# A change to a kernel

A Trainium2 kernel in raw Bass. Each change is traced through the code before it is run; then its result is given, and at the end why.

## The inputs

The reference program's inputs, by name, type and shape:

~~~text
x: float32 [64, 128, 384]
adj: int32 [64, 128, 128]
L0_gnn_W1: float32 [384, 384]
L0_gnn_b1: float32 [384]
L0_gnn_W2: float32 [384, 384]
L0_gnn_b2: float32 [384]
L0_gnn_W3: float32 [384, 384]
L0_gnn_b3: float32 [384]
L0_gnn_W4: float32 [384, 384]
L0_gnn_b4: float32 [384]
L0_ffn_weight_t: int8 [384, 384]
L0_ffn_bias: float32 [384]
~~~

## The kernel

This version passes the check below. Parts that the changes do not touch are left out, as marked.

~~~python
from contextlib import ExitStack
import concourse.bass as bass
from concourse import mybir
ALU = mybir.AluOpType
ACT = mybir.ActivationFunctionType
AX = mybir.AxisListType
F32 = mybir.dt.float32
F16 = mybir.dt.float16
BF16 = mybir.dt.bfloat16
I32 = mybir.dt.int32
U32 = mybir.dt.uint32
EPS = 1e-5
SCALE = 28.0
NEG = -1e9
KEEP = 3e38
ACT_SCALE = 0.02
EFF_SCALE = ACT_SCALE * 0.01
MAGIC = 1.5 * 2.0**23
XS = 16.0
PS = 4096.0
DIA, NOSELF, PRIOR = range(3)
BY_Y, BY_A, BY_V = range(3)
TINY = 1e-20
class Step:
    def __init__(self, eng, value, peeled):
        self.value = value
        self.peeled = peeled
        self.plus = {k: max(0, value + k) if peeled else value + k for k in (-2, -1, 0, 1, 2)}
        if not peeled:
            for k in self.plus:
                eng.compute_val(self.plus[k])
    def __add__(self, k):
        return self.plus[k]
    def __sub__(self, k):
        return self.plus[-k]
def build(nc, x, adj, W1, b1, W2, b2, W3, b3, W4, b4, Wq, bias, out):
    B, P, D = x.shape
    G = 4
    NG = B // G
    C = D // P
    Y2 = D + 1
    assert P == 128 and D % P == 0 and B % (2 * G) == 0 and D < 512
    with ExitStack() as ctx:
        def sb(name, shape, dt=F32):
            return ctx.enter_context(nc.sbuf_tensor(name, shape, dt))
        def sem(name):
            return ctx.enter_context(nc.semaphore(name))
        def sems(name, n):
            return [sem(f"{name}{i}") for i in range(n)]
        ps = ctx.enter_context(nc.psum_tensor("ps", [P, 8, 512], F32))
# ... lines 51 to 57 left out
        s_bank = ps[:, 3, :]
        w_in = sb("w_in", [P, 4, C, D + 1])
        wq_in = sb("wq_in", [P, C, D // 4], I32)
        wq = sb("wq", [P, C, D], BF16)
# ... lines 62 to 65 left out
        w4t = sb("w4t", [P, C, D])
        a32 = sb("a32", [P, C, D + 1])
        c32 = sb("c32", [P, D + 1])
        c_col = sb("c_col", [P, C])
        c_diag = sb("c_diag", [P, C, P])
        b3w4 = sb("b3w4", [P, D])
        y32 = sb("y32", [P, C, 2 * D])
        a_hi = sb("a_hi", [P, C, D], F16)
        a_lo = sb("a_lo", [P, C, D], F16)
        yw_hi = sb("yw_hi", [P, C, 2 * D + 2], F16)
        yw_lo = sb("yw_lo", [P, C, 2 * D + 2], F16)
        ident = sb("ident", [P, P])
        ident16 = sb("ident16", [P, P], F16)
        identb = sb("identb", [P, P], BF16)
        wmax = sb("wmax", [P, 3 * C + 2])
        wmax_all = sb("wmax_all", [P, 3 * C + 2])
        top = sb("top", [P, 3])
        pow2 = sb("pow2", [P, 3])
        rpow2 = sb("rpow2", [P, 3])
        w_scale = sb("w_scale", [P, 3])
        r_k = sb("r_k", [P, 1])
        beta_s = sb("beta_s", [P, 1])
# ... lines 88 to 123 left out
        ex = sb("ex", [P, 3, G, P])
        esum = sb("esum", [P, 3, G])
        rsum = sb("rsum", [P, 3, G])
        rr = sb("rr", [P, G])
        u = sb("u", [P, G, P])
        fexp = sb("fexp", [P, G, P])
        f2 = sb("f2", [P, G, P])
        fsum = sb("fsum", [P, G])
        rf = sb("rf", [P, G])
        fn = sb("fn", [P, G, P])
        pn = sb("pn", [P, G, P])
        f_hl = sb("f_hl", [P, 2, G, P], F16)
        ft_hl = sb("ft_hl", [P, 2, G, P], F16)
        pt_hi = sb("pt_hi", [P, G * P], F16)
        pt_lo = sb("pt_lo", [P, G * P], F16)
        gt_hi = sb("gt_hi", [P, G * P], F16)
        gt_lo = sb("gt_lo", [P, G * P], F16)
        x1 = sb("x1", [P, 2, G, D])
        st2 = sb("st2", [P, G, 6])
        mv2 = sb("mv2", [P, G, 2])
        ve2 = sb("ve2", [P, G])
        rs2 = sb("rs2", [P, G])
        mr2 = sb("mr2", [P, G])
        nm2 = sb("nm2", [P, G])
        xq = sb("xq", [P, G, D], BF16)
        xqt = sb("xqt", [P, G, C, P], BF16)
        flat_w = w_in[:].rearrange("p n c d -> p (n c d)")
        o_t = flat_w[:, 0:2 * G * D].rearrange("p (s g d) -> p s g d", s=2, g=G)
        v2 = flat_w[:, 2 * G * D:3 * G * D].rearrange("p (g d) -> p g d", g=G)
        w_loaded = sems("w_loaded", 4)
        b9_loaded = sem("b9_loaded")
        b_loaded = sem("b_loaded")
        wq_loaded = sem("wq_loaded")
        ident_zero = sem("ident_zero")
        ident_ready = sem("ident_ready")
        ident_cast = sem("ident_cast")
        wq_ready = sem("wq_ready")
        bwide_ready = sem("bwide_ready")
        prep_pe = sem("prep_pe")
        prep_sb = sem("prep_sb")
        prep_chain = sem("prep_chain")
        y_max_ready = sem("y_max_ready")
        y_max_shared = sem("y_max_shared")
        y_scale_ready = sem("y_scale_ready")
        yw_hi_ready = sem("yw_hi_ready")
        yw_ready = sem("yw_ready")
        a_max_ready = sem("a_max_ready")
        a_max_shared = sem("a_max_shared")
        v_ready = sem("v_ready")
        scales_ready = sem("scales_ready")
        a_hi_ready = sem("a_hi_ready")
        a_ready = sem("a_ready")
        b34_ready = sem("b34_ready")
        x_loaded = sems("x_loaded", 2)
        adj_loaded = sems("adj_loaded", 2)
        stored = sems("stored", 2)
        st1_done, mv1_done, ve1_done, rs1_done, mr1_done, nm1_done = (
            sem(n) for n in ("st1_done", "mv1_done", "ve1_done", "rs1_done", "mr1_done", "nm1_done"))
        xn_done = sem("xn_done")
        xb_done = sem("xb_done")
        xt_ps = sems("xt_ps", C)
        xt_hi_done = sems("xt_hi_done", C)
        xt_lo_done = sems("xt_lo_done", C)
        y_ps = sems("y_ps", 2 * G)
        y_hi_done = sems("y_hi_done", 2 * G)
        y_lo_done = sems("y_lo_done", 2 * G)
        q_ps = sems("q_ps", C)
        q_hi_done = sems("q_hi_done", C)
        q_lo_done = sems("q_lo_done", C)
        s_ps = sem("s_ps")
        keep_done = sem("keep_done")
# ... lines 195 to 200 left out
        pbias_done = sem("pbias_done")
        ex_done = sems("ex_done", 3)
        rsum_done = sem("rsum_done")
        rsum2_done = sem("rsum2_done")
# ... lines 205 to 220 left out
        gt_lo_done = sem("gt_lo_done")
        o_ps = sems("o_ps", G)
        x1_done = sems("x1_done", G)
        st2_done = sem("st2_done")
        mv2_done = sem("mv2_done")
# ... lines 226 to 229 left out
        xq_done = sem("xq_done")
        xqt_ps = sems("xqt_ps", 2)
        xqt_done = sems("xqt_done", 2)
        z_ps = sems("z_ps", G)
        x1b_done = sem("x1b_done")
        out_done = sems("out_done", G)
        x_dram = x.rearrange("(k g) n d -> k n g d", g=G)
        adj_dram = adj.rearrange("(k g) n m -> k n g m", g=G)
        out_dram = out.rearrange("(k g) n d -> k n g d", g=G)
        def steps(eng, step):
            for t in range(4):
                step(Step(eng, t, True), t % 2, t >= 1, t >= 2)
            with eng.Fori(0, (NG - 6) // 2) as i:
                for half in (0, 1):
                    step(Step(eng, 2 * i + (4 + half), False), half, True, True)
            step(Step(eng, NG - 2, True), NG % 2, True, True)
        def last(eng):
            return [Step(eng, NG + k, True) for k in (-1, 0, 1)]
        def slot_count(t, half, ahead):
            odd = (half + ahead) % 2
            if t.peeled:
                return 16 * ((t.value + ahead - odd) // 2 + 1)
            return (t.value + (ahead - odd + 2)) * 8
        block = ctx.enter_context(nc.Block())
        @block.sync
        def _(sp):
            def load(t, half, ahead):
                g, slot = t.value + ahead, (half + ahead) % 2
                sp.dma_start(x_t[:, slot], x_dram[g] if isinstance(g, int) else
                             x_dram[bass.ds(g, 1)].rearrange("k n g d -> (k n) g d")
                             ).then_inc(x_loaded[slot], 16)
                sp.dma_start(adj_t[:, slot], adj_dram[g] if isinstance(g, int) else
                             adj_dram[bass.ds(g, 1)].rearrange("k n g m -> (k n) g m")
                             ).then_inc(adj_loaded[slot], 16)
            first = Step(sp, 0, True)
            for n, w in ((3, W4), (2, W3), (1, W2), (0, W1)):
                sp.dma_start(w_in[:, n, :, 0:D], w.rearrange("(c p) d -> p c d", p=P)
                             ).then_inc(w_loaded[n], 16)
            load(first, 0, 0)
            load(first, 0, 1)
            sp.dma_start(wq_in[:], Wq.rearrange("(c p) m -> p c m", p=P)).then_inc(wq_loaded, 16)
            def step(t, half, b, c):
                if not (t.peeled and t.value + 2 >= NG):
                    sp.wait_ge(xb_done, t + 1)
                    sp.wait_ge(keep_done, t + 1)
                    sp.wait_ge(masked_done, t + 1)
                    load(t, half, 2)
                if c:
                    g = t.value - 2
                    for i in range(G):
                        sp.wait_ge(out_done[i], t - 1)
                    dst = out_dram[g] if isinstance(g, int) else \
                        out_dram[bass.ds(g, 1)].rearrange("k n g d -> (k n) g d")
                    sp.dma_start(dst, o_t[:, half]).then_inc(stored[half], 16)
            def finish():
                for g in (NG - 3, NG - 2):
                    for i in range(G):
                        sp.wait_ge(out_done[i], g + 1)
                    sp.dma_start(out_dram[g], o_t[:, g % 2]).then_inc(stored[g % 2], 16)
                for i in range(G):
                    sp.wait_ge(out_done[i], NG)
                    sp.dma_start(out_dram[NG - 1, :, i], o_t[:, 1, i]).then_inc(stored[1], 16)
                sp.wait_ge(stored[0], 16 * (NG // 2))
                sp.wait_ge(stored[1], 16 * (NG // 2 + G - 1))
            steps(sp, step)
            finish()
        @block.tensor
        def _(pe):
            def prep():
                bank = [0]
                def take():
                    i = bank[0]
                    if i >= 8:
                        pe.wait_ge(prep_sb, i - 7)
                    bank[0] += 1
                    return ps[:, i % 8, :]
                def summed(acc, width, stationary, moving):
                    for k in range(C):
                        mm = pe.matmul(acc[:, 0:width], stationary(k), moving(k),
                                       start=(k == 0), stop=(k == C - 1))
                    mm.then_inc(prep_pe, 1)
                pe.wait_ge(ident_ready, 1)
                for n in (3, 2):
                    pe.wait_ge(w_loaded[n], 16)
                    for i in range(C):
                        acc = take()
                        for k in range(C):
                            mm = pe.transpose(acc[:, P * k:P * (k + 1)],
                                              w_in[:, n, k, P * i:P * (i + 1)], ident[:])
                        mm.then_inc(prep_pe, 1)
                pe.wait_ge(b9_loaded, 16 * 3)
                pe.transpose(take()[:, 0:3 * C], b9[:], ident[0:3 * C, 0:3 * C]).then_inc(prep_pe, 1)
                pe.wait_ge(prep_sb, C)
                for i in range(C):
                    summed(take(), D, lambda k: w_in[:, 2, k, P * i:P * (i + 1)], lambda k: w4t[:, k, :])
                pe.wait_ge(w_loaded[0], 16)
                pe.wait_ge(w_loaded[1], 16)
                pe.wait_ge(prep_sb, 2 * C + 1)
                for i in range(C):
                    summed(take(), D + 1, lambda k: w_in[:, 0, k, P * i:P * (i + 1)],
                           lambda k: w_in[:, 1, k, :])
                pe.wait_ge(bwide_ready, 2)
                summed(take(), D + 1, lambda k: bwide[:, 0, k, :], lambda k: w_in[:, 1, k, :])
                pe.wait_ge(prep_sb, 2 + 3 * C)
                transposes_x(Step(pe, -1, True), False)
                summed(take(), D, lambda k: bwide[:, 1, k, :], lambda k: w4t[:, k, :])
                pe.wait_ge(prep_sb, 3 + 4 * C)
                pe.wait_ge(yw_ready, 1)
                pe.wait_ge(ident_cast, 1)
            def product(acc, pairs, opens=True, closes=True):
                for n, (st, mv) in enumerate(pairs):
                    mm = pe.matmul(acc, st, mv, start=(opens and n == 0), stop=(closes and n == len(pairs) - 1))
                return mm
            def transpose_x(chunk):
                for i in range(G):
                    mm = pe.transpose(xt_bank[chunk][:, P * i:P * (i + 1)],
                                      xn[:, i, P * chunk:P * (chunk + 1)], ident[:])
                mm.then_inc(xt_ps[chunk], 1)
            def y_unit(half, n):
                i, second = divmod(n, 2)
                lo, hi = (D, D + Y2) if second else (0, D)
                cols, rows = slice(lo, hi), slice(P * i, P * (i + 1))
                pairs = []
                for k in range(C):
                    pairs += [(xt_hi[:, half, k, rows], yw_hi[:, k, cols]),
                              (xt_hi[:, half, k, rows], yw_lo[:, k, cols]),
                              (xt_lo[:, half, k, rows], yw_hi[:, k, cols])]
                product(ring_w[n % 4][:, 0:hi - lo], pairs).then_inc(y_ps[n], 1)
            def q_unit(half, j):
                cols = slice(P * j, P * (j + 1))
                pairs = []
                for k in range(C):
                    pairs += [(a_hi[:, k, cols], xt_hi[:, half, k, :]), (a_hi[:, k, cols], xt_lo[:, half, k, :]),
                              (a_lo[:, k, cols], xt_hi[:, half, k, :])]
                product(q_bank[j], pairs).then_inc(q_ps[j], 1)
            def z_unit(i):
                product(ring_w[i][:, 0:D], [(xqt[:, i, k, :], wq[:, k, :]) for k in range(C)]
                        ).then_inc(z_ps[i], 1)
            def o_pairs(half, i):
                rows = slice(P * i, P * (i + 1))
                ys = 1 - half
                one, two = slice(0, D), slice(D, 2 * D)
                return ([(ft_hl[:, 0, i, :], y_hi[:, ys, i, one]), (ft_hl[:, 0, i, :], y_lo[:, ys, i, one]),
                         (ft_hl[:, 1, i, :], y_hi[:, ys, i, one])],
                        [(gt_hi[:, rows], y_hi[:, ys, i, two]), (gt_hi[:, rows], y_lo[:, ys, i, two]),
                         (gt_lo[:, rows], y_hi[:, ys, i, two])])
            def o_unit(half, i):
                f_pairs, pf_pairs = o_pairs(half, i)
                product(ring_w[i][:, 0:D], f_pairs + pf_pairs).then_inc(o_ps[i], 1)
            def transposes_x(t, b):
                pe.wait_ge(xn_done, t + 2)
                pe.wait_ge(ft_done, t + 0)
                transpose_x(0)
                pe.wait_ge(q_lo_done[1], t + 1)
                transpose_x(1)
                if b:
                    pe.wait_ge(gt_lo_done, t + 0)
                else:
                    pe.wait_ge(q_lo_done[0], t + 1)
                transpose_x(2)
            def quantised_t(h):
                for i in range(2):
                    for k in range(C):
                        mm = pe.transpose(u_bank[h][:, P * (C * i + k):P * (C * i + k + 1)],
                                          xq[:, 2 * h + i, P * k:P * (k + 1)], identb[:])
                mm.then_inc(xqt_ps[h], 1)
            def p_t(t, late=0):
                pe.wait_ge(pn_done, t + 0)
                for i in range(G):
                    mm = pe.transpose(pt_bank[late][:, P * i:P * (i + 1)], pn[:, i, :], ident[:])
                mm.then_inc(pt_ps, 1)
            def f_t(t, late=0):
                pe.wait_ge(f_lo_done, t + 0)
                for h in range(2):
                    for i in range(G):
                        mm = pe.transpose(ft_bank[late][:, P * (G * h + i):P * (G * h + i + 1)],
                                          f_hl[:, h, i, :], ident16[:])
                mm.then_inc(ft_ps, 1)
            def pf_t(t, late=0):
                pe.wait_ge(pt_lo_done, t + 0)
                for i in range(G):
                    rows = slice(P * i, P * (i + 1))
                    mm = product(gt_bank[late][:, rows], [
                        (f_hl[:, 0, i, :], pt_hi[:, rows]), (f_hl[:, 0, i, :], pt_lo[:, rows]),
                        (f_hl[:, 1, i, :], pt_hi[:, rows])])
                mm.then_inc(gt_ps, 1)
            def scores(t, half):
                pe.wait_ge(q_lo_done[2], t + 1)
                for i in range(G):
                    rows = slice(P * i, P * (i + 1))
                    pairs = []
                    for k in range(C):
                        pairs += [(q_hi[:, k, rows], xt_hi[:, half, k, rows]),
                                  (q_hi[:, k, rows], xt_lo[:, half, k, rows]),
                                  (q_lo[:, k, rows], xt_hi[:, half, k, rows])]
                    mm = product(s_bank[:, rows], pairs)
                mm.then_inc(s_ps, 1)
            def ys_and_q0(t, half, b, c):
                first = t.peeled and t.value == 0
# ... lines 429 to 451 left out
            def z_units(t, units):
                for n in units:
                    pe.wait_ge(xqt_done[n // 2], t - 1)
                    pe.wait_ge(y_lo_done[4 + n], t + 1)
                    z_unit(n)
            def o_units(t, half, c):
                pe.wait_ge(ft_done, t + 0)
                pe.wait_ge(gt_lo_done, t + 0)
                pe.wait_ge(y_lo_done[2 * G - 1], t + 0)
                for n in range(G):
                    if c:
                        pe.wait_ge(out_done[n], t - 1)
                    else:
                        pe.wait_ge(y_lo_done[4 + n], t + 1)
                    o_unit(half, n)
# ... lines 467 to 489 left out
            def finish():
                t, t1, t2 = last(pe)
                ys_and_q0(t, 1, True, True)
                pe.wait_ge(xqt_done[1], t - 1)
                q_unit(1, 1)
# ... lines 495 to 502 left out
                pf_t(t, 1)
                o_units(t, 1, False)
                for n in range(G):
                    if n == G // 2:
# ... lines 507 to 516 left out
                for n in range(G):
                    pe.wait_ge(out_done[n], t1 - 2)
                    product(ring_w[n][:, 0:D], o_pairs(0, n)[0], closes=False)
                pe.wait_ge(gt_lo_done, t1 + 0)
                for n in range(G):
                    product(ring_w[n][:, 0:D], o_pairs(0, n)[1], opens=False).then_inc(o_ps[n], 1)
                pe.wait_ge(xq_done, t1 - 1)
                quantised_t(0)
                quantised_t(1)
                for n in range(G):
                    pe.wait_ge(xqt_done[n // 2], t1 - 1)
                    pe.wait_ge(x1_done[n], t1 + 0)
                    z_unit(n)
                for h in range(2):
                    pe.wait_ge(xq_done, t2 - 1 + h)
                    quantised_t(h)
                    for n in (2 * h, 2 * h + 1):
                        pe.wait_ge(xqt_done[h], t2 - 1)
                        pe.wait_ge(out_done[n], t2 - 2)
                        z_unit(n)
            prep()
            steps(pe, step)
            finish()
        @block.scalar
        def _(act):
            for n, row in enumerate((b1, b2, b3)):
                act.dma_start(b9[C * n:C * (n + 1), :], row.rearrange("(c p) -> c p", p=P)
                              ).then_inc(b9_loaded, 16)
            for n, row in enumerate((b3, b4, bias)):
                act.dma_start(brow[:, n, :], row.rearrange("(a d) -> a d", a=1).to_broadcast([P, D])
                              ).then_inc(b_loaded, 16)
            def prep():
                n = [0]
                def copy(dst, last=True):
                    acc = ps[:, n[0] % 8, 0:dst.shape[-1]]
                    act.wait_ge(prep_pe, n[0] + 1)
                    n[0] += 1
                    nc.scalar.activation(dst, acc, ACT.Copy).then_inc(prep_sb, 1)
                for i in range(C):
                    copy(w4t[:, i])
                for i in range(C):
                    copy(y32[:, i, 0:D])
                act.wait_ge(w_loaded[1], 16)
                act.wait_ge(prep_pe, 2 * C + 1)
                nc.scalar.activation(w_in[:, 1, :, D], ps[:, 2 * C, C:2 * C], ACT.Copy)
                copy(bcol[:].rearrange("p n c -> p (n c)"))
                for i in range(C):
                    copy(y32[:, i, D:2 * D])
                act.wait_ge(y_scale_ready, 1)
                for i in range(C):
                    nc.scalar.activation(yw_hi[:, i, 0:2 * D], y32[:, i], ACT.Copy,
                                         scale=w_scale[:, BY_Y:BY_Y + 1]).then_inc(yw_hi_ready, 1)
                for i in range(C):
                    copy(a32[:, i])
                copy(c32[:])
                xt_high(Step(act, -1, True), 1)
                copy(b3w4[:])
                act.wait_ge(scales_ready, 1)
                nc.scalar.activation(a_hi[:], a32[:, :, 0:D], ACT.Copy,
                                     scale=w_scale[:, BY_A:BY_A + 1]).then_inc(a_hi_ready, 1)
                act.wait_ge(wq_loaded, 16)
                nc.scalar.activation(
                    wq[:].rearrange("p c d -> p (c d)"),
                    wq_in[:].rearrange("p c d -> p (c d)").bitcast(mybir.dt.int8), ACT.Copy
                    ).then_inc(wq_ready, 1)
            def bounds(t, half):
                act.wait_ge(keep_done, t + 1)
                act.wait_ge(scores_read, t + 0)
                nc.scalar.activation(bound[:, 0], keep0[:, half], ACT.Identity, bias=neg_s[:], scale=KEEP)
                nc.scalar.activation(bound[:, 1], keep1[:], ACT.Identity, bias=neg_s[:],
                                     scale=KEEP).then_inc(bound_done, 1)
            def y_high(t, half, n):
                i, second = divmod(n, 2)
                lo, hi = (D, D + Y2) if second else (0, D)
                act.wait_ge(y_ps[n], t + 1)
                nc.scalar.activation(y_hi[:, half, i, lo:hi], ring_w[n % 4][:, 0:hi - lo],
                                     ACT.Copy).then_inc(y_hi_done[n], 1)
            def exps(t, kind):
                for i in range(G):
                    ins = nc.scalar.activation(ex[:, kind, i], masked[:, kind, i], ACT.Exp,
                                               bias=ebias[:, kind, i:i + 1], scale=k_att[:],
                                               accum_out=esum[:, kind, i:i + 1])
                ins.then_inc(ex_done[kind], 1)
            def exps_att(t, kind):
                act.wait_ge(ebias_done, t + 0)
                act.wait_ge((u_done, None, pn_done)[kind and 2], t - 1)
                act.wait_ge((rsum2_done, None, rsum_done)[kind and 2], t - 1)
                exps(t, kind)
            def xt_high(t, half):
                act.wait_ge(s_ps, t + 0)
                for k in range(C):
                    act.wait_ge(xt_ps[k], t + 2)
                    nc.scalar.activation(xt_hi[:, 1 - half, k, :], xt_bank[k], ACT.Copy
                                         ).then_inc(xt_hi_done[k], 1)
            def q_high(t, j):
                act.wait_ge(q_ps[j], t + 1)
                if j == 0:
                    act.wait_ge(s_ps, t + 0)
                nc.scalar.activation(q_hi[:, j, :], q_bank[j], ACT.Identity,
                                     bias=c_s[:, j:j + 1]).then_inc(q_hi_done[j], 1)
            def exp_fused(t):
                act.wait_ge(u_done, t + 0)
                act.wait_ge(rr_done, t + 0)
                act.wait_ge(f2_done, t - 1)
                for i in range(G):
                    ins = nc.scalar.activation(fexp[:, i], u[:, i], ACT.Exp, scale=rr[:, i:i + 1])
                ins.then_inc(fexp_done, 1)
            def exp_prior(t):
                act.wait_ge(pbias_done, t + 1)
                act.wait_ge(u_done, t + 0)
                act.wait_ge(rsum2_done, t + 0)
                exps(t, PRIOR)
            def norm50(half, graphs, closes=True):
                for i in graphs:
                    ins = nc.scalar.activation(v2[:, i], x1[:, half, i], ACT.Identity,
                                               bias=nm2[:, i:i + 1], scale=rs2[:, i:i + 1])
                if closes:
                    ins.then_inc(v2_done, 1)
            def quantised_sb(t):
                act.wait_ge(z_ps[G - 1], t - 2)
                for h in range(2):
                    act.wait_ge(xqt_ps[h], t - 1)
                    nc.scalar.activation(
                        xqt[:, 2 * h:2 * h + 2].rearrange("p g c m -> p (g c m)"),
                        u_bank[h][:, 0:2 * D], ACT.Copy).then_inc(xqt_done[h], 1)
            def f_high(t):
                act.wait_ge(fn_done, t + 0)
                act.wait_ge(gt_ps, t - 1)
                act.wait_ge(ft_ps, t - 1)
                nc.scalar.activation(f_hl[:, 0], fn[:], ACT.Copy, scale=PS).then_inc(f_hi_done, 1)
            def p_t_high(t, late=0):
                act.wait_ge(pt_ps, t + 0)
                nc.scalar.activation(pt_hi[:], pt_bank[late], ACT.Copy, scale=PS).then_inc(pt_hi_done, 1)
            def f_t_sb(t, late=0):
                act.wait_ge(ft_ps, t + 0)
                act.wait_ge(o_ps[G - 1], t - 1)
                nc.scalar.activation(ft_hl[:].rearrange("p h g m -> p (h g m)"),
                                     ft_bank[late], ACT.Copy).then_inc(ft_done, 1)
            def pf_t_high(t, late=0):
                act.wait_ge(gt_ps, t + 0)
                nc.scalar.activation(gt_hi[:], gt_bank[late], ACT.Copy, scale=1.0 / PS
                                     ).then_inc(gt_hi_done, 1)
            def to_q0(t, half, b, c):
# ... lines 660 to 684 left out
            def step(t, half, b, c):
                to_q0(t, half, b, c)
                if b:
                    p_t_high(t)
                    f_t_sb(t)
                q_high(t, 1)
                if b:
                    pf_t_high(t)
                q_high(t, 2)
                xt_high(t, half)
                exp_prior(t)
            def finish():
                t, t1, t2 = last(act)
                to_q0(t, 1, True, True)
                q_high(t, 1)
                q_high(t, 2)
# ... lines 701 to 710 left out
                act.wait_ge(xq_done, t1 - 2)
                norm50(0, (0, 1), False)
                f_t_sb(t1, 1)
                pf_t_high(t1, 1)
# ... lines 715 to 723 left out
            finish()
        @block.vector
        def _(dve):
            chained = [0]
            def chain(ins):
                chained[0] += 1
                ins.then_inc(prep_chain, 1)
                dve.wait_ge(prep_chain, chained[0])
            def stats1(t, half, ahead, i):
                if i == 0:
                    dve.wait_ge(nm1_done, t + ahead)
                    dve.wait_ge(x_loaded[(half + ahead) % 2], slot_count(t, half, ahead))
                ins = nc.vector.bn_stats(st1[:, i], x_t[:, (half + ahead) % 2, i])
                if i == G - 1:
                    ins.then_inc(st1_done, 1)
            def means1(t, ahead):
                dve.wait_ge(ident_ready, 1)
                dve.wait_ge(st1_done, t + (ahead + 1))
                for i in range(G):
                    ins = nc.vector.bn_aggr(mv1[:, i], st1[:, i])
                ins.then_inc(mv1_done, 1)
            def keeps(t, half):
                dve.wait_ge(adj_loaded[half], slot_count(t, half, 0))
                dve.wait_ge(bound_done, t + 0)
                nc.vector.tensor_scalar(keep0[:, half], adj_t[:, half], 0.0, None, ALU.not_equal)
                nc.vector.tensor_scalar(keep1[:], adj_t[:, half], 1.0, None, ALU.not_equal
                                        ).then_inc(keep_done, 1)
            def prep():
                chain(nc.vector.memset(mhalf[:], -0.5))
                dve.wait_ge(ident_ready, 1)
                nc.vector.tensor_copy(ident16[:], ident[:])
                nc.vector.tensor_copy(identb[:], ident[:]).then_inc(ident_cast, 1)
                def greatest(n, src):
                    return nc.vector.tensor_reduce(wmax[:, n:n + 1], src, AX.X, ALU.max,
                                                   apply_absolute_value=True)
                for i in range(C):
                    dve.wait_ge(prep_sb, C + 1 + i)
                    greatest(i, y32[:, i, 0:D])
                dve.wait_ge(prep_sb, 2 * C + 1)
                for n, src in enumerate((0, 2)):
                    nc.vector.tensor_copy(bwide[:, n], bcol[:, src].rearrange("p (c o) -> p c o", o=1)
                                          .to_broadcast([P, C, P])).then_inc(bwide_ready, 1)
                first = Step(dve, 0, True)
                for i in range(G):
                    stats1(first, 0, 0, i)
                means1(first, 0)
                for i in range(C):
                    dve.wait_ge(prep_sb, 2 + 2 * C + i)
                    ins = greatest(C + i, y32[:, i, D:2 * D])
                ins.then_inc(y_max_ready, 1)
                def scales(lo, hi):
                    chain(nc.vector.tensor_scalar(top[:, lo:hi], top[:, lo:hi], TINY, None, ALU.max))
                    chain(nc.vector.tensor_scalar(pow2[:, lo:hi].bitcast(U32), top[:, lo:hi].bitcast(U32),
                                                  0x7F800000, None, ALU.bitwise_and))
                    chain(nc.vector.reciprocal(rpow2[:, lo:hi], pow2[:, lo:hi]))
                    return nc.vector.tensor_scalar(w_scale[:, lo:hi], rpow2[:, lo:hi], 4.0, None, ALU.mult)
                dve.wait_ge(y_max_shared, 1)
                chain(nc.vector.tensor_reduce(top[:, BY_Y:BY_Y + 1], wmax_all[:, 0:2 * C], AX.X, ALU.max))
                scales(BY_Y, BY_Y + 1).then_inc(y_scale_ready, 1)
                for i in range(C):
                    dve.wait_ge(yw_hi_ready, i + 1)
                    ins = nc.vector.scalar_tensor_tensor(
                        yw_lo[:, i, 0:2 * D], y32[:, i], w_scale[:, BY_Y:BY_Y + 1], yw_hi[:, i, 0:2 * D],
                        ALU.mult, ALU.subtract)
                ins.then_inc(yw_ready, 1)
                for i in range(C):
                    dve.wait_ge(prep_sb, 2 + 3 * C + i)
                    greatest(2 * C + i, a32[:, i, 0:D])
                greatest(3 * C + 1, a32[:, :, D])
                dve.wait_ge(prep_sb, 2 + 4 * C)
                greatest(3 * C, c32[:, 0:D]).then_inc(a_max_ready, 1)
                xt_low(Step(dve, -1, True), 1)
                dve.wait_ge(a_max_shared, 1)
                nc.vector.tensor_copy(top[:, BY_V:BY_V + 1], wmax_all[:, 3 * C + 1:3 * C + 2])
                chain(nc.vector.tensor_reduce(top[:, BY_A:BY_A + 1], wmax_all[:, 2 * C:3 * C + 1], AX.X,
                                              ALU.max))
                chain(scales(BY_A, BY_V + 1))
                pow_a, rpow_a = pow2[:, BY_A:BY_A + 1], rpow2[:, BY_A:BY_A + 1]
                scale_a, scale_v = w_scale[:, BY_A:BY_A + 1], w_scale[:, BY_V:BY_V + 1]
                chain(nc.vector.tensor_scalar(yw_hi[:, :, 2 * D], a32[:, :, D], scale_v, None, ALU.mult))
                nc.vector.scalar_tensor_tensor(yw_lo[:, :, 2 * D], a32[:, :, D], scale_v,
                                               yw_hi[:, :, 2 * D], ALU.mult, ALU.subtract
                                               ).then_inc(v_ready, 1)
                chain(nc.vector.tensor_tensor(c_diag[:], c32[:, 0:D].rearrange("p (c m) -> p c m", c=C),
                                              ident[:].rearrange("p (o m) -> p o m", o=1)
                                              .to_broadcast([P, C, P]), ALU.mult))
                chain(nc.vector.tensor_reduce(c_col[:], c_diag[:], AX.X, ALU.add))
                units = SCALE * XS * XS * 4.0
                nc.vector.tensor_scalar(r_k[:], pow2[:, BY_V:BY_V + 1], rpow_a, XS, ALU.mult, ALU.mult)
                nc.vector.tensor_scalar(k_att[:], pow_a, 1.0 / units, None, ALU.mult)
                nc.vector.tensor_scalar(k_neg[:], pow_a, -1.0 / units, None, ALU.mult)
                nc.vector.tensor_scalar(neg_s[:], rpow_a, NEG * units, None, ALU.mult)
                nc.vector.tensor_scalar(six_s[:], rpow_a, 6.0 * units, None, ALU.mult)
                nc.vector.tensor_scalar(k_out[:], pow2[:, BY_Y:BY_Y + 1], 1.0 / (4.0 * XS * PS), None, ALU.mult)
                nc.vector.tensor_scalar(beta_s[:], c32[:, D:D + 1], scale_a, XS * XS, ALU.mult, ALU.mult)
                nc.vector.tensor_scalar(c_s[:], c_col[:], scale_a, XS, ALU.mult, ALU.mult
                                        ).then_inc(scales_ready, 1)
                dve.wait_ge(prep_sb, 3 + 4 * C)
                dve.wait_ge(b_loaded, 16 * 3)
                chain(nc.vector.tensor_tensor(b34[:], b3w4[:], brow[:, 0, :], ALU.add))
                nc.vector.tensor_tensor(b34[:], b34[:], brow[:, 1, :], ALU.add).then_inc(b34_ready, 1)
                dve.wait_ge(a_hi_ready, 1)
                nc.vector.scalar_tensor_tensor(a_lo[:], a32[:, :, 0:D], scale_a, a_hi[:],
                                               ALU.mult, ALU.subtract).then_inc(a_ready, 1)
                dve.wait_ge(scales_ready, 1)
            def y_low(t, half, n):
                i, second = divmod(n, 2)
                lo, hi = (D, D + Y2) if second else (0, D)
                dve.wait_ge(y_hi_done[n], t + 1)
                nc.vector.tensor_tensor(y_lo[:, half, i, lo:hi], ring_w[n % 4][:, 0:hi - lo],
                                        y_hi[:, half, i, lo:hi], ALU.subtract).then_inc(y_lo_done[n], 1)
            def final(t, half, n):
                dve.wait_ge(z_ps[n], t - 1)
                nc.vector.scalar_tensor_tensor(o_t[:, half, n], ring_w[n][:, 0:D], EFF_SCALE,
                                               o_t[:, half, n], ALU.mult, ALU.add).then_inc(out_done[n], 1)
            def x1_rows(t, half, n):
                dve.wait_ge(o_ps[n], t + 0)
                nc.vector.scalar_tensor_tensor(x1[:, 1 - half, n], ring_w[n][:, 0:D], k_out[:],
                                               xb[:, 1 - half, n], ALU.mult, ALU.add).then_inc(x1_done[n], 1)
            def row_stats(t, prev, n, closes=False):
                dve.wait_ge(x1_done[n], t + 0)
                ins = nc.vector.bn_stats(st2[:, n], x1[:, prev, n])
                if closes:
                    ins.then_inc(st2_done, 1)
            def q_low(t, j):
                dve.wait_ge(q_hi_done[j], t + 1)
                nc.vector.scalar_tensor_tensor(q_lo[:, j, :], q_bank[j], c_s[:, j:j + 1],
                                               q_hi[:, j, :], ALU.add, ALU.subtract).then_inc(q_lo_done[j], 1)
            def xt_low(t, half):
                for k in range(C):
                    dve.wait_ge(xt_hi_done[k], t + 2)
                    nc.vector.tensor_tensor(xt_lo[:, 1 - half, k, :], xt_bank[k],
                                            xt_hi[:, 1 - half, k, :], ALU.subtract
                                            ).then_inc(xt_lo_done[k], 1)
# ... lines 858 to 883 left out
            def prior(t, half):
                dve.wait_ge(bound_done, t + 1)
                dve.wait_ge(ex_done[PRIOR], t + 0)
                nc.vector.scalar_tensor_tensor(masked[:, PRIOR], adj_t[:, half], six_s[:], bound[:, 0],
                                               ALU.mult, ALU.min).then_inc(masked_done, 1)
                dve.wait_ge(masked_done, t + 1)
                nc.vector.tensor_reduce(mx_prior[:], masked[:, PRIOR], AX.X, ALU.max
                                        ).then_inc(mx_prior_done, 1)
                dve.wait_ge(mx_prior_done, t + 1)
                nc.vector.tensor_scalar(allm[:], mx_prior[:], neg_s[:], None, ALU.is_le)
                nc.vector.tensor_scalar(ebias[:, PRIOR], mx_prior[:], k_neg[:], None, ALU.mult
                                        ).then_inc(pbias_done, 1)
            def clip(graphs):
                lo, hi = graphs
                nc.vector.tensor_scalar(v2[:, lo:hi], v2[:, lo:hi], 127.0, -128.0, ALU.min, ALU.max
                                        ).then_inc(vc_done, 1)
            def quantise(graphs):
                lo, hi = graphs
                nc.vector.tensor_scalar(xq[:, lo:hi], v2[:, lo:hi], MAGIC, -MAGIC, ALU.add, ALU.add
                                        ).then_inc(xq_done, 1)
            def sums_dia_prior(t):
                dve.wait_ge(ex_done[DIA], t + 0)
                dve.wait_ge(ex_done[PRIOR], t + 0)
                dve.wait_ge(fexp_done, t - 1)
                nc.vector.reciprocal(rsum[:, DIA], esum[:, DIA])
                nc.vector.reciprocal(rsum[:, PRIOR], esum[:, PRIOR]).then_inc(rsum2_done, 1)
            def sums_product(t):
                dve.wait_ge(rsum2_done, t + 0)
                nc.vector.tensor_tensor(rr[:], rsum[:, DIA], rsum[:, PRIOR], ALU.mult).then_inc(rr_done, 1)
            def sums_noself(t):
                dve.wait_ge(ex_done[NOSELF], t + 0)
                dve.wait_ge(pn_done, t - 1)
                nc.vector.reciprocal(rsum[:, NOSELF], esum[:, NOSELF]).then_inc(rsum_done, 1)
            def fusion(t, prev):
                dve.wait_ge(fexp_done, t + 0)
                dve.wait_ge(fn_done, t - 1)
                for i in range(G):
                    ins = nc.vector.scalar_tensor_tensor(f2[:, i], keep0[:, prev, i], allm[:, i:i + 1],
                                                         fexp[:, i], ALU.max, ALU.mult,
                                                         accum_out=fsum[:, i:i + 1])
                ins.then_inc(f2_done, 1)
                dve.wait_ge(f2_done, t + 0)
                nc.vector.reciprocal(rf[:], fsum[:]).then_inc(rf_done, 1)
            def f_low(t):
                dve.wait_ge(f_hi_done, t + 0)
                nc.vector.scalar_tensor_tensor(f_hl[:, 1], fn[:], PS, f_hl[:, 0], ALU.mult,
                                               ALU.subtract).then_inc(f_lo_done, 1)
            def p_t_low(t, late=0):
                dve.wait_ge(pt_hi_done, t + 0)
                nc.vector.scalar_tensor_tensor(pt_lo[:], pt_bank[late], PS, pt_hi[:], ALU.mult,
                                               ALU.subtract).then_inc(pt_lo_done, 1)
            def pf_t_low(t, late=0):
                dve.wait_ge(gt_hi_done, t + 0)
                nc.vector.scalar_tensor_tensor(gt_lo[:], gt_bank[late], 1.0 / PS, gt_hi[:], ALU.mult,
                                               ALU.subtract).then_inc(gt_lo_done, 1)
            def means2(count, graphs):
                dve.wait_ge(ident_ready, 1)
                dve.wait_ge(st2_done, count)
                for i in graphs:
                    ins = nc.vector.bn_aggr(mv2[:, i], st2[:, i])
                ins.then_inc(mv2_done, 1)
# ... lines 945 to 985 left out
            def step(t, half, b, c):
                prev = 1 - half
                to_q0(t, half, b, c, True)
                if c:
                    dve.wait_ge(x1b_done, t - 1)
# ... lines 991 to 1001 left out
                q_low(t, 2)
                xt_low(t, half)
                if b:
                    dve.wait_ge(xb_done, t + 0)
# ... lines 1006 to 1013 left out
                    row_stats(t, prev, 2)
                    row_stats(t, prev, 3, True)
                    means2(t + 0, range(G))
            def finish():
                t, t1, t2 = last(dve)
                to_q0(t, 1, True, True, False)
                prior(t, 1)
                q_low(t, 1)
# ... lines 1022 to 1037 left out
                sums_noself(t1)
                row_stats(t, 0, 3, True)
                means2(t + 0, range(G))
                fusion(t1, 1)
# ... lines 1042 to 1058 left out
                row_stats(t1, 1, 0)
                row_stats(t1, 1, 1, True)
                means2(t1 + 0, (0, 1))
                x1_rows(t1, 0, 2)
                x1_rows(t1, 0, 3)
                row_stats(t1, 1, 2)
                row_stats(t1, 1, 3, True)
                means2(t1 + 1, (2, 3))
                for h in range(2):
# ... lines 1068 to 1082 left out
        def _(pool):
            nc.gpsimd.memset(ident[:], 0.0).then_inc(ident_zero, 1)
            pool.wait_ge(ident_zero, 1)
            nc.gpsimd.affine_select(out=ident[:], in_=ident[:], compare_op=ALU.not_equal, fill=1.0, base=0,
                                    pattern=[[-1, P]], channel_multiplier=1).then_inc(ident_ready, 1)
            def norm_coefficients(mv, ve, rs, mr, nm, mv_done, ve_done, rs_done, mr_done, nm_done, scale,
                                  count, graphs=(0, G)):
                cols = slice(*graphs)
                pool.wait_ge(ident_ready, 1)
                pool.wait_ge(mv_done, count)
                nc.gpsimd.tensor_scalar(ve[:, cols], mv[:, cols, 1], scale**-2, EPS * scale**-2, ALU.mult, ALU.add
                                        ).then_inc(ve_done, 1)
                pool.wait_ge(ve_done, count)
                nc.gpsimd.tensor_tensor(rs[:, cols], ve[:, cols], mhalf[:, cols], ALU.pow).then_inc(rs_done, 1)
                pool.wait_ge(rs_done, count)
                nc.gpsimd.tensor_tensor(mr[:, cols], mv[:, cols, 0], rs[:, cols], ALU.mult).then_inc(mr_done, 1)
                pool.wait_ge(ident_ready, 1)
                pool.wait_ge(mr_done, count)
                nc.gpsimd.tensor_scalar(nm[:, cols], mr[:, cols], -1.0, 0.0, ALU.mult, ALU.add).then_inc(nm_done, 1)
            def coefficients1(t, ahead):
                norm_coefficients(mv1, ve1, rs1, mr1, nm1, mv1_done, ve1_done, rs1_done, mr1_done, nm1_done, XS,
                                  t + (ahead + 1))
            def normalise(t, half, ahead):
                pool.wait_ge(ident_ready, 1)
                pool.wait_ge(nm1_done, t + (ahead + 1))
                for k in range(C):
                    pool.wait_ge(xt_ps[k], t + ahead)
                for i in range(G):
                    ins = nc.gpsimd.tensor_scalar(xn[:, i], x_t[:, (half + ahead) % 2, i], rs1[:, i:i + 1],
                                                  nm1[:, i:i + 1], ALU.mult, ALU.add)
                ins.then_inc(xn_done, 1)
            def coefficients2(t, count, graphs):
                pool.wait_ge(ident_ready, 1)
                pool.wait_ge(v2_done, t - 2)
                norm_coefficients(mv2, ve2, rs2, mr2, nm2, mv2_done, ve2_done, rs2_done, mr2_done, nm2_done,
                                  1.0 / ACT_SCALE, count, graphs)
            def x1_bias(half, graphs):
                lo, hi = graphs
                nc.gpsimd.tensor_tensor(
                    o_t[:, half, lo:hi], x1[:, half, lo:hi], brow[:, 2, :].rearrange("p (o d) -> p o d", o=1)
                    .to_broadcast([P, hi - lo, D]), ALU.add).then_inc(x1b_done, 1)
            def exps_product(t):
                pool.wait_ge(ex_done[DIA], t + 0)
                pool.wait_ge(ex_done[PRIOR], t + 0)
                pool.wait_ge(fexp_done, t - 1)
                nc.gpsimd.tensor_tensor(u[:], ex[:, DIA], ex[:, PRIOR], ALU.mult).then_inc(u_done, 1)
            def p_norm(t):
                pool.wait_ge(rsum_done, t + 0)
                pool.wait_ge(pt_ps, t - 1)
                nc.gpsimd.tensor_tensor(pn[:], ex[:, NOSELF], rsum[:, NOSELF].rearrange("p (g o) -> p g o", o=1)
                                        .to_broadcast([P, G, P]), ALU.mult).then_inc(pn_done, 1)
            def f_norm(t):
                pool.wait_ge(rf_done, t + 0)
                pool.wait_ge(f_lo_done, t - 1)
                nc.gpsimd.tensor_tensor(fn[:], f2[:], rf[:].rearrange("p (g o) -> p g o", o=1)
                                        .to_broadcast([P, G, P]), ALU.mult).then_inc(fn_done, 1)
            def x_bias(t, half):
                for n in range(G):
                    pool.wait_ge(x1_done[n], t - 1)
                nc.gpsimd.tensor_tensor(
                    xb[:, half], x_t[:, half], b34[:].rearrange("p (o d) -> p o d", o=1)
                    .to_broadcast([P, G, D]), ALU.add).then_inc(xb_done, 1)
            def to_f(t, half, b, c):
                if c:
                    coefficients2(t, t - 1, (0, G))
                    if not (t.peeled and t.value < 4):
                        pool.wait_ge(stored[half], slot_count(t, half, -4))
                    x1_bias(half, (0, G))
                if b:
                    exps_product(t)
                    p_norm(t)
                    f_norm(t)
            def step(t, half, b, c):
                to_f(t, half, b, c)
                coefficients1(t, 1)
                normalise(t, half, 1)
                x_bias(t, half)
            def finish():
                t, t1, t2 = last(pool)
                to_f(t, 1, True, True)
                x_bias(t, 1)
                exps_product(t1)
# ... lines 1165 to 1174 left out
            pool.wait_ge(prep_chain, 1)
            coefficients1(Step(pool, 0, True), 0)
            pool.wait_ge(y_max_ready, 1)
            nc.gpsimd.partition_all_reduce(wmax_all[:, 0:2 * C], wmax[:, 0:2 * C], P,
                                           bass.bass_isa.ReduceOp.max).then_inc(y_max_shared, 1)
            normalise(Step(pool, 0, True), 0, 0)
            pool.wait_ge(a_max_ready, 1)
            nc.gpsimd.partition_all_reduce(wmax_all[:, 2 * C:], wmax[:, 2 * C:], P,
# ... lines 1183 to 1186 left out
_INS = ['x', 'adj', 'L0_gnn_W1', 'L0_gnn_b1', 'L0_gnn_W2', 'L0_gnn_b2', 'L0_gnn_W3', 'L0_gnn_b3',
        'L0_gnn_W4', 'L0_gnn_b4', 'L0_ffn_weight_t', 'L0_ffn_bias']
def kernel(**inputs):
    import numpy as np
    import concourse.bacc as bacc
    from concourse.bass_utils import run_bass_kernel_spmd
    nc = bacc.Bacc("TRN2", target_bir_lowering=False, num_devices=1)
    arrays, args = {}, []
    for name in _INS:
# ... lines 1196 to 1199 left out
        args.append(nc.dram_tensor(name, a.shape, mybir.dt.from_np(a.dtype), kind="ExternalInput").ap())
    args.append(nc.dram_tensor("out", arrays["x"].shape, F32, kind="ExternalOutput").ap())
# ... lines 1202 to 1205 left out
~~~

## The check

Each version is built for the chip and then run in the instruction-level simulator with its race detector on. The run must end, and the outputs must be finite and agree with the reference within bounds. A version can fail by a data race, a semaphore race, a deadlock, NaN or inf, wrong values, a read of memory that it has not written, or a refusal by the build. The simulator fills memory that was never written with NaN and refuses most reads of bytes that still belong to an earlier tile.

## Change 1, to the kernel above

~~~diff
--- before.py
+++ after.py
@@ -262,7 +262,10 @@
                              adj_dram[bass.ds(g, 1)].rearrange("k n g m -> (k n) g m")
                              ).then_inc(adj_loaded[slot], 16)
             first = Step(sp, 0, True)
-            for n, w in ((3, W4), (2, W3), (1, W2), (0, W1)):
+            for n, w in ((3, W4), (2, W3)):
+                for k in range(C):
+                    sp.dma_start(w_in[:, n, k, 0:D], w[P * k:P * (k + 1), :]).then_inc(w_loaded[n], 16)
+            for n, w in ((1, W2), (0, W1)):
                 sp.dma_start(w_in[:, n, :, 0:D], w.rearrange("(c p) d -> p c d", p=P)
                              ).then_inc(w_loaded[n], 16)
             load(first, 0, 0)
@@ -310,13 +313,14 @@
                     mm.then_inc(prep_pe, 1)
                 pe.wait_ge(ident_ready, 1)
                 for n in (3, 2):
-                    pe.wait_ge(w_loaded[n], 16)
-                    for i in range(C):
-                        acc = take()
-                        for k in range(C):
-                            mm = pe.transpose(acc[:, P * k:P * (k + 1)],
+                    accs = [take() for i in range(C)]
+                    for k in range(C):
+                        pe.wait_ge(w_loaded[n], 16 * (k + 1))
+                        for i in range(C):
+                            mm = pe.transpose(accs[i][:, P * k:P * (k + 1)],
                                               w_in[:, n, k, P * i:P * (i + 1)], ident[:])
-                        mm.then_inc(prep_pe, 1)
+                            if k == C - 1:
+                                mm.then_inc(prep_pe, 1)
                 pe.wait_ge(b9_loaded, 16 * 3)
                 pe.transpose(take()[:, 0:3 * C], b9[:], ident[0:3 * C, 0:3 * C]).then_inc(prep_pe, 1)
                 pe.wait_ge(prep_sb, C)
@@ -328,10 +332,10 @@
                 for i in range(C):
                     summed(take(), D + 1, lambda k: w_in[:, 0, k, P * i:P * (i + 1)],
                            lambda k: w_in[:, 1, k, :])
+                pe.wait_ge(prep_sb, 2 + 3 * C)
+                transposes_x(Step(pe, -1, True), False)
                 pe.wait_ge(bwide_ready, 2)
                 summed(take(), D + 1, lambda k: bwide[:, 0, k, :], lambda k: w_in[:, 1, k, :])
-                pe.wait_ge(prep_sb, 2 + 3 * C)
-                transposes_x(Step(pe, -1, True), False)
                 summed(take(), D, lambda k: bwide[:, 1, k, :], lambda k: w4t[:, k, :])
                 pe.wait_ge(prep_sb, 3 + 4 * C)
                 pe.wait_ge(yw_ready, 1)
@@ -568,8 +572,8 @@
                                          scale=w_scale[:, BY_Y:BY_Y + 1]).then_inc(yw_hi_ready, 1)
                 for i in range(C):
                     copy(a32[:, i])
+                xt_high(Step(act, -1, True), 1)
                 copy(c32[:])
-                xt_high(Step(act, -1, True), 1)
                 copy(b3w4[:])
                 act.wait_ge(scales_ready, 1)
                 nc.scalar.activation(a_hi[:], a32[:, :, 0:D], ACT.Copy,
@@ -790,9 +794,9 @@
                     dve.wait_ge(prep_sb, 2 + 3 * C + i)
                     greatest(2 * C + i, a32[:, i, 0:D])
                 greatest(3 * C + 1, a32[:, :, D])
+                xt_low(Step(dve, -1, True), 1)
                 dve.wait_ge(prep_sb, 2 + 4 * C)
                 greatest(3 * C, c32[:, 0:D]).then_inc(a_max_ready, 1)
-                xt_low(Step(dve, -1, True), 1)
                 dve.wait_ge(a_max_shared, 1)
                 nc.vector.tensor_copy(top[:, BY_V:BY_V + 1], wmax_all[:, 3 * C + 1:3 * C + 2])
                 chain(nc.vector.tensor_reduce(top[:, BY_A:BY_A + 1], wmax_all[:, 2 * C:3 * C + 1], AX.X,
~~~

### Trace

1. Hunks, in order.
 a. Sync loads: W4 and W3 go from one DMA each into `w_in[:, n, :, 0:D]` to C DMAs each into `w_in[:, n, k, 0:D]`, all incrementing `w_loaded[n]` by 16. W2 and W1 stay whole.
 b. Tensor prep: the C banks are taken up front, the loop is chunk-outer, and the wait is `w_loaded[n]` at `16 * (k + 1)`.
 c. Tensor prep: `transposes_x` and its `prep_sb` wait move ahead of the c32 product.
 d. Scalar prep: `xt_high` moves ahead of `copy(c32[:])`.
 e. Vector prep: `xt_low` moves ahead of the `prep_sb` wait and the maximum over c32.

2. Hunk a, addresses. The old view `w.rearrange("(c p) d -> p c d", p=P)` puts row P*c+p at partition p, chunk c. The new source `w[P * k:P * (k + 1), :]` puts row P*k+p at partition p, chunk k. The bytes are the same, and dim 0 holds 128 partitions. `b9[C * n:...]` with `ident[0:3 * C, 0:3 * C]` leaves C symbolic; D < 512 gives C at most 3, so C = 3 is used below. The addresses hold up.

3. Hunk a, counts. For n = 3 the sync queue issues chunks 0, 1 and 2 back to back with no wait between them, so three DMAs are in flight on `w_loaded[3]`, whose total becomes 48. The same holds for `w_loaded[2]`. The printed waits on these two are in the PE prep only; other engines' waits name `w_loaded[0]` and `w_loaded[1]`, which still total 16 each.

4. Hunk b, waits. Trips for n = 3: k = 0 waits for 16, k = 1 for 32, k = 2 for 48. The question is whether 16 means that chunk 0 has landed. The +16 of one 128-partition load is the sum of increments from the SDMA engines that carry it, and these finish independently. The Trainium skill's page on DMA says that two DMAs in flight sharing one semaphore let a wait for the earlier one's total pass before that DMA has landed, because early engine completions of the later one fill the count. It asks for one semaphore per in-flight slot.

5. The same with numbers: a 128-partition chunk sprays over 16 engines. Engine 0 may finish its shares of chunks 0 and 1 and post 2 while engine 15 has posted 0. A value of 16 can therefore be made of 12 increments from chunk 0 and 4 from chunk 1. Then `pe.transpose(accs[i][:, 0:P], w_in[:, 3, 0, ...], ident[:])` reads partitions of chunk 0 that are still being written. The value 32 has the same ambiguity among three DMAs; only 48 is unambiguous. Being issued on one queue does not make 16 mean chunk 0: that page says completion is not FIFO per issuing engine.

6. Does another line order chunk 0 before the first transpose? Ahead of it stands only `pe.wait_ge(ident_ready, 1)`, which comes from the pool's `affine_select`. The sync engine waits for nothing between its loads. The wait at 16 is the sole guard, and increments of three different DMAs can meet it. This is a semaphore race at the first chunk of W4, repeated at k = 1 and for W3.

7. Does the passing version share semaphores in this way elsewhere? `b9_loaded` takes three DMAs, but its wait is for 16 * 3, the whole. `b_loaded` likewise waits for 16 * 3. The last stores to `stored[1]` are waited for at their grand total. `x_loaded` is split in two, one per slot, and a slot's next load follows `xb_done`, which comes after that slot's earlier data was read. No printed partial wait in the old code has two DMAs of one semaphore in flight, so the partial waits of hunk b are new in kind.

8. Hunk b, banks. `take()` gives 0, 1, 2 for n = 3 and 3, 4, 5 for n = 2, all below 8, so no `prep_sb` wait arises. At k = 2 the transposes for i = 0, 1, 2 each increment `prep_pe`, giving 1 to 3 and then 4 to 6. Matmuls complete in program order, so when bank i's increment comes, its chunks 0 and 1 are written. Each transpose writes its own 128 columns and nothing accumulates, so clearing written bits harms nothing. The order in which ACT drains banks, n[0] % 8, still matches.

9. Hunk c, deadlock. Copies raise `prep_sb` thus: w4t 3, y32 low 6, bcol 7, y32 high 10, a32 13, c32 14, b3w4 15. `pe.wait_ge(prep_sb, 2 + 3 * C)` needs 11, the first a32 copy. That copy needs `prep_pe` 11, which comes from the a32 products PE has already issued. `transposes_x` at t = -1 needs `xn_done` 1, while its `ft_done` and `q_lo_done` waits clamp to 0. `xn_done` comes from `normalise`, after `y_max_ready`, which needs `prep_sb` up to 10. Nothing there waits for c32, so PE proceeds.

10. Hunks d and e, deadlock. ACT after a32 waits for `xt_ps`, then copies c32 on `prep_pe` 14, which PE issues after the transposes. DVE's `xt_low` waits for `xt_hi_done`, then for `prep_sb` 14. `a_max_ready` follows, and the pool has finished `normalise` by then. No cycle.

11. Hunk c, banks. c32 is take 13, bank 5, waiting for `prep_sb` 6; b3w4 is take 14, bank 6, waiting for 7. Both are met. The lines defining `xt_bank` are left out. The old order let the transposes start at `prep_sb` 11 while takes 11, 12 and 13 (banks 3, 4, 5) could be undrained, and let b3w4 write bank 6 beside the reads of `xt_bank`. A passing version with that freedom is consistent with `xt_bank` lying outside these banks, though the definition is unseen. No conflict follows from the printed lines.

12. Operands of the moved vector and scalar work are unchanged, and `xt_hi` has its producer before `xt_low` through `xt_hi_done`. The last hunks carry no finding.

13. Weighing. The reordering of c32 and the x transposes looks sound. The chunked loads do not: the waits at 16 and 32 on a semaphore with three DMAs in flight do not identify which chunk landed. The resulting unordered read of `w_in` is a consequence of the same fault, but the ambiguous wait is met first, at the first W4 chunk. The forecast is a semaphore race; the remaining doubt is whether the checker treats DMAs of one queue as completing in order.

Verdict before the run: it fails with a semaphore race (chance of passing: 13 in 100).

### Result

The version failed with a semaphore race.

~~~text
SemaphoreRace: PE (I-189) waits for semaphore $103 w_loaded3 >= 16, which can be met by SP (I-52) (incremented it to 16) and also by SP (I-54) (incremented it to 48): on hardware the wait may pass after either.
~~~

## Trying a fix

Steps 4 to 6 found this: `w_loaded3` is `w_loaded[3]`, PE (I-189) is the wait at k = 0, and SP (I-52) and SP (I-54) are chunks 0 and 2. Every chunk needs its own semaphore; W3's waits on `w_loaded[2]` need the same.

~~~diff
--- before.py
+++ after.py
@@ -151,5 +151,5 @@
         o_t = flat_w[:, 0:2 * G * D].rearrange("p (s g d) -> p s g d", s=2, g=G)
         v2 = flat_w[:, 2 * G * D:3 * G * D].rearrange("p (g d) -> p g d", g=G)
-        w_loaded = sems("w_loaded", 4)
+        w_loaded = sems("w_loaded", 2 + 2 * C)
         b9_loaded = sem("b9_loaded")
         b_loaded = sem("b_loaded")
@@ -265,5 +265,5 @@
             for n, w in ((3, W4), (2, W3)):
                 for k in range(C):
-                    sp.dma_start(w_in[:, n, k, 0:D], w[P * k:P * (k + 1), :]).then_inc(w_loaded[n], 16)
+                    sp.dma_start(w_in[:, n, k, 0:D], w[P * k:P * (k + 1), :]).then_inc(w_loaded[n + 2 * k], 16)
             for n, w in ((1, W2), (0, W1)):
                 sp.dma_start(w_in[:, n, :, 0:D], w.rearrange("(c p) d -> p c d", p=P)
@@ -316,5 +316,5 @@
                     accs = [take() for i in range(C)]
                     for k in range(C):
-                        pe.wait_ge(w_loaded[n], 16 * (k + 1))
+                        pe.wait_ge(w_loaded[n + 2 * k], 16)
                         for i in range(C):
                             mm = pe.transpose(accs[i][:, P * k:P * (k + 1)],
~~~

With C = 3, W3's chunks use indices 2, 4, 6 and W4's use 3, 5, 7; each semaphore counts one DMA, so 16 means that chunk alone. Indices 0 and 1 keep W1 and W2. Four semaphores are added, and the left-out declarations hide the total against the limit. The reordered x transposes could still hide a bank conflict, but step 11 makes that unlikely. A pass is expected. Chance of passing: 87 in 100.

The patched version passed the check.

The patched version passed; it was not run on a chip. The pass also settles the forecast's doubt about the semaphore total: the build took four more. The patch cures the fault and adds no order beyond each chunk's own landing: loads stay back to back and the chunk-outer transposes remain. It gives up only those semaphores. No other printed wait needs the same mend. The reordered hunks passed together; none is proven alone.

## Why change 1 failed

The deciding rule is in the Trainium skill's DMA page, and the message agrees with it: the engines that carry a DMA finish independently, so a count short of the total, which increments of several DMAs in flight can fill, does not prove that any given one of them has landed. A chip would be exposed to the same harm: `pe.transpose` could read stale partitions of `w_in` (not run). In the original kernel each weight was one DMA, so the wait was for the semaphore's whole total.

The trace in hindsight. Steps 4 to 6 decided it and hold. Step 3 has a slip without effect: of the printed waits outside the tensor engine, the only one on these semaphores is the scalar engine's on `w_loaded[1]`, and `w_loaded[0]` is waited for by the tensor engine alone. The result settles the doubt in step 13: being on one queue does not make the checker accept 16 on a shared semaphore as the first DMA. The final count in the message also fits C = 3, which step 2 derived as an upper bound and then assumed. Step 11 rested on the left-out definition of `xt_bank`. The patched version keeps the moved `transposes_x`, `xt_high` and `xt_low` and passes, which agrees with steps 9 to 12 without testing any of those hunks alone.

To carry over. When several DMAs increment one semaphore, as when one DMA is split into pieces that are consumed one by one, check each partial wait. Either its piece has a semaphore of its own, or every increment that the wait does not count is ordered after the wait or after the increments that it counts. A shared semaphore with several pieces in flight and no such order is meaningful only at the full total.
